# A change to a kernel

A Trainium2 kernel in raw Bass. Each change is traced through the code before it is run; then its result is given, and at the end why.

## The inputs

The reference program's inputs, by name, type and shape:

~~~text
x: float32 [3125, 256]
src: int32 [53125]
dst: int32 [53125]
edge_attr_3: float32 [53125, 3]
L0_gnn_W: float32 [256, 256]
L0_gnn_a_src: float32 [8, 32]
L0_gnn_a_dst: float32 [8, 32]
L0_gnn_edge_W: float32 [256, 3]
L0_gnn_edge_b: float32 [256]
L0_gnn_bias: float32 [256]
L1_gnn_W1l: float32 [256, 256]
L1_gnn_b1l: float32 [256]
L1_gnn_W1r: float32 [256, 256]
L1_gnn_W2l: float32 [256, 256]
L1_gnn_b2l: float32 [256]
L1_gnn_W2r: float32 [256, 256]
L1_gnn_W3l: float32 [256, 256]
L1_gnn_b3l: float32 [256]
L1_gnn_W3r: float32 [256, 256]
L2_gnn_W: float32 [256, 256]
L2_gnn_b: float32 [256]
L3_gnn_W0: float32 [256, 256]
L3_gnn_al0: float32 [4, 64]
L3_gnn_ar0: float32 [4, 64]
L3_gnn_b0: float32 [256]
L3_gnn_W1: float32 [256, 256]
L3_gnn_al1: float32 [4, 64]
L3_gnn_ar1: float32 [4, 64]
L3_gnn_b1: float32 [256]
~~~

## The kernel

This version passes the check below. Parts that the changes do not touch are left out, as marked.

~~~python
import concourse.bass as bass
from concourse import mybir
from contextlib import ExitStack
F32 = mybir.dt.float32
I32 = mybir.dt.int32
BF16 = mybir.dt.bfloat16
F16 = mybir.dt.float16
ALU = mybir.AluOpType
ACT = mybir.ActivationFunctionType
AX = mybir.AxisListType
N, E, D = 3125, 53125, 256
P = 128
FC = D // P
TILES = -(-E // P)
# ... lines 15 to 17 left out
CW = 4 * P
CHUNKS = [(0, P)] + [(lo, CW) for lo in range(P, NPAD, CW)]
NCH = len(CHUNKS)
# ... lines 21 to 23 left out
BIG = 1.0e30
EPS = 1e-5
TW = D + 16
T = 8
NG = TILES // T
SLOTS = T + 1
LINKS = T + 2
# ... lines 31 to 33 left out
ATT = [l for l in range(NL) if LAYERS[l][0] != "sum"]
# ... lines 35 to 44 left out
STORES = [[0, 0]]
for _c in range(NCH * (NL + 1)):
# ... lines 47 to 53 stand in the diff
TABLES_ASIDE = 16 * 4
ASIDE = 16 * 3 * 4
SUM_BUFS = 4
PENS = 3 * P + 1
TQ = TILES // 4
PARTS = 3
LANDED_BEFORE = {l: 16 * T * NG // SUM_BUFS * ATT.index(l) for l in ATT}
PACK = 4
PACKS = TILES // PACK
# ... lines 63 to 65 left out
NCK = -(-PACKS // CP)
CC = 448
WIDTHS = [CC] * (NCK - 1) + [200]
FULL = CP * (NCK - 1)
# ... lines 70 to 73 left out
NQ = ROWS // HQ
# ... lines 75 to 83 left out
def gnn_program(nc, a, out, stop):
    last_stage = NL - 1 if stop is None else stop
    ctx = ExitStack()
    with ctx:
        def sb(name, shape, dt=F32):
            return ctx.enter_context(nc.sbuf_tensor(name, shape, dt))
# ... lines 90 to 102 left out
        bias = sb("bias", [P, 7, FC])
        w_enc = sb("w_enc", [4 * PARTS * PARTS, D], BF16)
        ident = sb("ident", [P, P])
# ... lines 106 to 111 left out
        one = sb("one", [1, 1])
        head_of = {8: sb("head_of8", [8, FC, P]), 4: sb("head_of4", [4, FC, P])}
# ... lines 114 to 139 left out
        high_row = high_rows.rearrange("p (h e) -> p h e", h=2)
        near = sb("near", [P, 2, T, 4 * PARTS], BF16)
# ... lines 142 to 152 stand in the diff
        edge_hot = [low[:, b * T * P:(b + 1) * T * P].rearrange("p (t n) -> p t n", t=T) for b in range(2)]
        edge_sums = low[:, 2 * T * P:2 * T * P + 2 * (9 + D)].rearrange("p (b d) -> p b d", b=2)
# ... lines 155 to 188 left out
        al = sb("al", [P, 64])
        al3 = sb("al3", [P, 64])
# ... lines 191 to 204 stand in the diff
        other_f = sb("other_f", [4, FC])
        part = [rows[:, i * FC * CW:(i + 1) * FC * CW].rearrange("p (f n) -> p f n", f=FC) for i in range(4)]
# ... lines 207 to 211 left out
        def tb(w, b):
            at = 4 * FC * CW + CW + b * 4 * w
            return rows[:, at:at + 4 * w].rearrange("p (k w) -> p k w", k=4)
# ... lines 215 to 219 left out
        pens_of_tile = rT[0:TQ, 1, 640:640 + 4 * PENS].rearrange("p (j w) -> p j w", j=4)
        ps = ctx.enter_context(nc.psum_tensor("ps", [P, 8, 512], F32))
# ... lines 222 to 226 left out
        more_ps = ps[:, 6:8, 0:SPAN]
        alT_ps = ps[0:64, 5, 0:P]
# ... lines 229 to 235 stand in the diff
        gat_ex_ps = [ps[:, 1, b * 4 * T:(b + 1) * 4 * T].rearrange("p (t h) -> p t h", t=T) for b in range(2)]
        gat_max_ps = ps[0:32, 1, 128:256]
# ... lines 238 to 247 left out
        pen_ends = nc.dram_tensor("pen_ends", (2, TILES), F32, kind="Internal").ap()
        adjacency = nc.dram_tensor("adjacency", (NCK * P, ROWS * CC), F16, kind="Internal").ap()
        inverse_degrees = nc.dram_tensor("inverse_degrees", (1, NPAD), F32, kind="Internal").ap()
        pen_rows = nc.dram_tensor("pen_rows", (TILES, PENS), F32, kind="Internal").ap()
# ... lines 252 to 263 left out
        seg_landed = [sem("seg_landed0"), sem("seg_landed1")]
# ... lines 265 to 295 left out
        rescaled = sem("rescaled")
        al_ready = sem("al_ready")
        alT_ready = sem("alT_ready")
        scans_ready = sem("scans_ready")
        last_ready = sem("last_ready")
        carry_ready = sem("carry_ready")
        carryT_ready = sem("carryT_ready")
        shift_ready = sem("shift_ready")
        back_ready = sem("back_ready")
        ex_ready = sem("ex_ready")
        resc_ready = sem("resc_ready")
# ... lines 307 to 347 left out
        class Steps:
# ... lines 349 to 356 left out
            def done(self, ins):
                self.k += 1
                ins.then_inc(self.s, 1)
                return self.base + self.i * self.per + self.k
            def wait(self, at):
                self.eng.wait_ge(self.s, at)
            def then(self, ins):
                self.wait(self.done(ins))
# ... lines 365 to 368 left out
        def wait_alone(eng, s, value):
            eng.wait_ge(s, value)
            eng.sem_inc(passed, 1)
# ... lines 372 to 424 left out
        def src_rows(l, par):
            W = LAYERS[l][2]
            at = par * T * TW
            return rows[:, at:at + T * W].rearrange("p (t w) -> p t w", t=T)
# ... lines 429 to 451 left out
        def tables_landed(eng, l, par, h):
            if l == 0:
                eng.wait_ge(seg_landed[par], SEG_LOADS[l] * (h + 1))
            else:
                eng.wait_ge(gat_seg_landed[par], SEG_LOADS[l] * (NG // SEGS * (l - 5) + h + 1))
# ... lines 457 to 460 left out
        def edge_pe(pe, l, turns, sum_turns):
# ... lines 462 to 468 stand in the diff
            def encode(m, j, h, q):
# ... lines 470 to 474 left out
                for i in range(2):
                    k = 2 * q + i
                    ins = mm(enc_ps[:, i, :], attr[:, par, k * P:(k + 1) * P], w_enc[:, :], start=True, stop=True)
                ins.then_inc(enc_ready, 1)
            def spread(m, j, h, q):
# ... lines 480 to 485 left out
                for i in range(2):
                    k = 2 * q + i
                    ins = mm(ps[:, i, 0:TW], edge_turned[:, par, k, :], spans[:, k, :], start=True, stop=True)
                ins.then_inc(h_ready, 1)
            def turn_scores(n):
                if not (isinstance(n, int) and n == 0):
# ... lines 492 to 516 stand in the diff
                             start=k == 0, stop=k == T - 1)
                return ins
# ... lines 519 to 523 left out
            def turned(par):
                for f in range(FC):
                    nc.tensor.transpose(gat_ps[par][:, f * P:(f + 1) * P], edge_sums[:, par, f * P:(f + 1) * P], ident[:, :])
                return nc.tensor.transpose(edge_den_ps[par], edge_sums[:, par, D:D + 9], ident[:, :])
# ... lines 528 to 541 left out
            def step(g, h, j):
                n = None if is_last(g) else g + 1
                m = None if n is None or is_last(n) else n + 1
                of_m = (m, *next_group(j, h, 2))
                if m is not None:
# ... lines 547 to 550 left out
                if n is not None:
                    turn_scores(n)
# ... lines 553 to 565 stand in the diff
                    spread(*of_m, 3)
                if n is not None:
                    turn_back(n)
                turn_sums(g, j)
                if n is not None:
# ... lines 571 to 575 left out
            spread(1, 1, 0, 0)
            encode(1, 1, 0, 1)
# ... lines 578 to 587 stand in the diff
            gat_loop(pe, step)
        def adjacency_pe(pe):
            mm = nc.tensor.matmul
            pe.wait_ge(row_out, ROWS)
            for j in range(PACKS):
                if j >= 4:
                    pe.wait_ge(adj_copied, 2 * (j - 3))
                for k in range(PACK):
# ... lines 596 to 600 left out
                    for h, (at, end) in enumerate(HALVES):
                        ins = mm(adj_ps[j % 4][:, h, 0:(end - at) * SPAN], lo, hot[:, at * SPAN:end * SPAN],
                                 start=k == 0, stop=k == PACK - 1 and j % CP == 0)
                    ins.then_inc(key_used, 1)
                if j % CP > 0:
                    shared = pe.value_load(place[0:1, j:j + 1], min_val=0, max_val=CC)
                    pe.wait_ge(adj_copied, 2 * j)
                    for h, (at, end) in enumerate(HALVES):
                        of_row = adj_ps[j % 4][:, h, 0:(end - at) * SPAN].rearrange("p (t n) -> p t n", n=SPAN)
                        ins = mm(of_row[:, :, 0:1], ident16[:, :], adj_stage[j // CP % 2][:, at:end, bass.ds(shared, 1)],
# ... lines 611 to 613 left out
        def sum_pe(pe, l, turns, sum_turns):
            mm = nc.tensor.matmul
# ... lines 616 to 649 left out
        def gat_pe(pe, l, turns, sum_turns):
            mm = nc.tensor.matmul
            H = 4
            TH = T * H
# ... lines 654 to 663 left out
            def turn_scores(n):
                wait_alone(pe, al_ready, ag + n + 1)
                nc.tensor.transpose(alT_ps[0:TH, :], al3[:, 0:TH], ident[:, :]).then_inc(alT_ready, 1)
            def turn_back(n):
                wait_alone(pe, shift_ready, ag + n + 1)
                nc.tensor.transpose(back_ps[:, 0:TH], shifted[0:TH, :], ident[0:TH, 0:TH]).then_inc(back_ready, 1)
            def rescales(n, par):
                if not (isinstance(n, int) and n == 0):
                    pe.wait_ge(rescaled, ag + n)
                wait_alone(pe, ex_ready, ag + n + 1)
                mm(gat_resc_ps, head_any[:, :], resc_by_f[par][:, :], start=True, stop=True).then_inc(resc_ready, 1)
# ... lines 675 to 729 left out
        def node_pe(pe, s):
            mm = nc.tensor.matmul
# ... lines 732 to 778 left out
            def spread_rstd(i):
                n = CHUNKS[i][1]
                pe.wait_ge(diag_ready, lb + i + 1)
                mm(ps[:, 2, 0:n], mean_w[:, :], diag[:, 0:n], start=True, stop=True).then_inc(rstd_ready, 1)
# ... lines 783 to 834 left out
        def edge_act(act, l):
            H = 8
            TH = T * H
            def hot(g, par, half):
# ... lines 839 to 845 left out
                for k in range(4 * half, 4 * half + 4):
                    ins = nc.scalar.activation(edge_hot[par][:, k, :], iota[:, 0:P], ACT.Abs, scale=-1.0,
                                               bias=local[:, bass.ds(g * T + k, 1)])
                if half == 1:
                    ins.then_inc(hot_step, 1)
                    act.wait_ge(hot_step, g + 1)
                    nc.scalar.activation(edge_hot[par], edge_hot[par], ACT.Relu, scale=-1.0, bias=unit[:, :]).then_inc(onehot_ready, 1)
            def encoded(m, q):
                at = 4 * m + q
                act.wait_ge(enc_ready, at + 1)
                if not (isinstance(at, int) and at < 2):
                    act.wait_ge(prod_ready, at - 1)
                nc.scalar.activation(enc[:, q % 2, :, :].rearrange("p t (h d) -> p t h d", h=H)[:, :, :, 1:HEAD],
# ... lines 859 to 869 stand in the diff
            def node_sums_out(g, j):
# ... lines 871 to 874 left out
            def step(g, h, j):
                n = None if is_last(g) else g + 1
                m = None if n is None or is_last(n) else n + 1
                b = (j + 1) % SUM_BUFS
                if m is not None:
                    encoded(m, 0)
                    encoded(m, 1)
                if n is not None:
                    hot(n, b % 2, 0)
                if m is not None:
                    encoded(m, 2)
                if n is not None:
                    hot(n, b % 2, 1)
                if m is not None:
                    encoded(m, 3)
                node_sums_out(g, j)
                if n is not None:
# ... lines 892 to 894 left out
            nc.scalar.activation(enc.rearrange("p b t (h d) -> p (b t h) d", h=H)[:, :, 0:1], unit[:, :].unsqueeze(2).broadcast_to([P, 4 * H, 1]), ACT.Copy)
# ... lines 896 to 904 left out
        def gat_act(act, l):
            H = 4
            TH = T * H
            ag, gl = NG * ATT.index(l), NG * (l - 5)
            def hot(g, par):
                act.wait_ge(windows_done, ag + g - 1)
                for k in range(T):
                    ins = nc.scalar.activation(gat_hot[par][:, k, :], iota[:, 0:P], ACT.Abs, scale=-1.0,
                                               bias=local[:, bass.ds(g * T + k, 1)])
                ins.then_inc(hot_step, 1)
                act.wait_ge(hot_step, ag + g + 1)
                nc.scalar.activation(gat_hot[par], gat_hot[par], ACT.Relu, scale=-1.0, bias=unit[:, :]).then_inc(onehot_ready, 1)
            def weights(n, b):
                act.wait_ge(shift_ready, ag + n + 1)
# ... lines 919 to 923 left out
                nc.scalar.activation(src_rows(l, b)[:, :, D:D + H], exponents, ACT.Exp).then_inc(ex_ready, 1)
# ... lines 925 to 973 left out
        def node_act(act, s):
# ... lines 975 to 985 left out
            def stds(i):
                nk = CHUNKS[i][1] // P
                act.wait_ge(var_ready, lb + i + 1)
                nc.scalar.activation(std[:, i % 2, 0:nk], ps[:, 2, 0:nk], ACT.Sqrt, bias=eps[:, :]).then_inc(std_ready, 1)
# ... lines 990 to 1002 left out
            def roots_out(i):
                lo, n = CHUNKS[i]
                if s in ROOT_STAGES and not last:
                    act.wait_ge(root_ready, NCH * ROOT_STAGES.index(s) + i + 1)
                    for f in range(FC):
                        if s < 3:
                            ins = nc.scalar.activation(acc[:, f, lo:lo + n], ps[:, 4 + f, 0:n], ACT.Identity,
                                                       bias=bias[:, s + 1, f:f + 1])
# ... lines 1011 to 1041 left out
                    rows_out(i, 1)
        def edge_dve(dve, l, ch, turns, sum_turns):
# ... lines 1044 to 1050 stand in the diff
                par, turn = pair_of(j, h)
                dve.wait_ge(high_landed[par], 16 * (turn + 1))
                V.tensor_scalar(edge_turned[:, par, :, :].rearrange("p t e -> p (t e)"), high_row[:, par, :], rank[:, 0:1],
                                None, ALU.is_equal).then_inc(edge_turned_ready, 1)
            def products(m, q):
                at = 4 * m + q
                dve.wait_ge(enc_copied, at + 1)
                dve.wait_ge(h_ready, at + 1)
                V.tensor_tensor(prod[:, q % 2, :, :], enc[:, q % 2, :, :], h_ps[:, :, H:TW], ALU.mult).then_inc(prod_ready, 1)
            def reductions(m, q):
                if q == 0 and not (isinstance(m, int) and m == 0):
                    dve.wait_ge(al_ready, m)
                dve.wait_ge(prod_ready, 4 * m + q + 1)
                V.tensor_reduce(grid(al)[:, 2 * q:2 * q + 2, :], prod[:, q % 2, :, :].rearrange("p t (h d) -> p t h d", h=H),
                                AX.X, ALU.add).then_inc(reduced, 1)
            def edge_scores(n, b, h):
# ... lines 1067 to 1073 stand in the diff
                dve.wait_ge(alT_ready, n + 1)
                aT, pn = alT_ps[0:TH, :], pens[0:TH, par, 0:P + 1]
                V.tensor_tensor_scan(fwd[0:TH, :], pn[:, 0:P], aT, -BIG, ALU.add, ALU.max)
# ... lines 1077 to 1102 stand in the diff
                    dve.wait_ge(ex_ready, g + 1)
                x = src_rows(l, b)[:, 4 * half:4 * half + 4, :]
                z = x[:, :, H:TW].rearrange("p t (h d) -> p t h d", h=H)[:, :, :, 1:HEAD]
                V.tensor_tensor(z, z, x[:, :, 0:H].unsqueeze(3).broadcast_to([P, 4, H, D // H]), ALU.mult).then_inc(msg_ready, 1)
            def rescale_node(g, par):
                node = V.value_load(base[0:1, bass.ds(g, 1)], min_val=0, max_val=N)
                if isinstance(g, int) and g == 0:
                    dve.wait_ge(acc_cleared, 1)
# ... lines 1111 to 1119 stand in the diff
                win = acc[:, :, bass.ds(node, P)]
                return V.tensor_tensor(win, win, gat_ps[par].rearrange("p (f n) -> p f n", f=FC), ALU.add)
            def add_group(g, par):
                node = V.value_load(base[0:1, bass.ds(g, 1)], min_val=0, max_val=N)
                dve.wait_ge(added, g + 1)
                dve.wait_ge(rescaled, g + 1)
# ... lines 1126 to 1146 left out
            def step(g, h, j):
                n = None if is_last(g) else g + 1
                m = None if n is None or is_last(n) else n + 1
                of_n, of_x = next_group(j, h, 1), next_group(j, h, 3)
                messages(g, j, 0)
                if m is not None and not is_last(m):
# ... lines 1153 to 1155 left out
                if m is not None:
                    products(m, 0)
                if n is not None:
                    edge_scores(n, *of_n)
                messages(g, j, 1)
                if m is not None:
                    reductions(m, 0)
                if n is not None:
                    scans(n, *of_n)
# ... lines 1165 to 1188 stand in the diff
                reductions(0, q)
            turned_hots(1, 1, 0)
            turned_hots(2, 2, 0)
            products(1, 0)
            edge_scores(0, 0, 0)
# ... lines 1194 to 1203 stand in the diff
            ch.flat()
            gat_loop(dve, step, ch, EDGE_STEPS)
            add_group(NG - 1, 1)
        def adjacency_dve(dve):
            V = nc.vector
            def lo_hots(b):
                if b > 1:
                    dve.wait_ge(key_used, LO_TILES * (b - 1))
                V.tensor_tensor(lo_hot[b % 2], iota16[:, 0:P].unsqueeze(1).broadcast_to([P, LO_TILES, P]),
                                lo_of[:, b * LO_TILES:(b + 1) * LO_TILES].unsqueeze(2).broadcast_to([P, LO_TILES, P]),
# ... lines 1214 to 1221 left out
        def sum_dve(dve, l, turns, sum_turns, more_turns):
# ... lines 1223 to 1227 left out
            for c in range(NCK):
# ... lines 1229 to 1234 left out
                if mean:
                    V.tensor_tensor(weighed[c % 2][:, :, 0:width], summed,
                                    norm[:, bass.ds(node, width)].unsqueeze(1).broadcast_to([P, FC, width]), ALU.mult).then_inc(window_weighed, 1)
# ... lines 1238 to 1242 left out
            def window(w):
                steps = [0]
                def then(ins):
                    steps[0] += 1
                    ins.then_inc(more_step, 1)
                    dve.wait_ge(more_step, more_turns.now() * MORE_STEPS + steps[0])
# ... lines 1249 to 1268 left out
                V.tensor_tensor(more_lo_hot, iota16[:, 0:P].unsqueeze(1).broadcast_to([P, PACK, P]),
                                lo_of[:, bass.ds(j * PACK, PACK)].unsqueeze(2).broadcast_to([P, PACK, P]), ALU.is_equal).then_inc(more_ready, 1)
                at = V.value_load(at_of[0:1, :], min_val=0, max_val=N)
# ... lines 1272 to 1278 left out
                if mean:
                    then(V.tensor_tensor(more_weighed, more_ps, norm[:, bass.ds(at, SPAN)].unsqueeze(1).broadcast_to([P, FC, SPAN]), ALU.mult))
# ... lines 1281 to 1289 left out
        def gat_dve(dve, l, ch, turns, sum_turns):
            V = nc.vector
            H = 4
            TH = T * H
            HL = H * LINKS
            ag, gl = NG * ATT.index(l), NG * (l - 5)
            node_reg = dve.alloc_register(f"node{l}")
            grid = lambda x: x[:, 0:TH].rearrange("p (t h) -> p t h", h=H)
# ... lines 1298 to 1301 left out
            def edge_scores(n, b, h):
                dve.wait_ge(er_ready, gl + n + 1)
                ch.then(V.tensor_reduce(grid(al), er_ps.rearrange("p t k h -> p t h k"), AX.X, ALU.add))
                rows_landed(dve, l, b, h)
                ch.then(V.tensor_tensor(grid(al), grid(al), src_rows(l, b)[:, :, D:D + H], ALU.add))
                V.scalar_tensor_tensor(al3[:, 0:TH], al[:, 0:TH], 0.2, al[:, 0:TH], ALU.mult, ALU.max).then_inc(al_ready, 1)
            def scans(n, j):
                dve.wait_ge(alT_ready, ag + n + 1)
                aT, pn = alT_ps[0:TH, :], gat_pens[j][0:TH, 0:P + 1]
                V.tensor_tensor_scan(fwd[0:TH, :], pn[:, 0:P], aT, -BIG, ALU.add, ALU.max)
                V.tensor_tensor_scan(bwd[0:TH, ::-1], pn[:, 1:P + 1][:, ::-1], aT[:, ::-1], -BIG, ALU.add,
# ... lines 1313 to 1332 stand in the diff
                dve.sem_inc(seg_free, 1)
            def messages(g, b, half):
                if half == 0:
                    dve.wait_ge(ex_ready, ag + g + 1)
                x = src_rows(l, b)[:, 4 * half:4 * half + 4, :]
                V.tensor_tensor(x[:, :, 0:D].rearrange("p t (h d) -> p t h d", h=H), x[:, :, 0:D].rearrange("p t (h d) -> p t h d", h=H),
                                gat_ex_ps[b % 2][:, 4 * half:4 * half + 4, :].unsqueeze(3).broadcast_to([P, 4, H, D // H]), ALU.mult).then_inc(msg_ready, 1)
            def rescale_node(g, par):
                node = V.value_load(base[0:1, bass.ds(g, 1)], min_val=0, max_val=N)
                dve.wait_ge(resc_ready, ag + g + 1)
                dve.wait_ge(added, ag + g + 1)
                col = acc[:, :, bass.ds(node, 1)]
                V.tensor_tensor(col, col, gat_resc_ps.unsqueeze(2), ALU.mult)
                dcol = den[0:H, bass.ds(node, 1)]
                V.tensor_tensor(dcol, dcol, resc_h[par][0:H, :], ALU.mult).then_inc(rescaled, 1)
# ... lines 1348 to 1352 left out
            def add_group(g, par):
                node = V.value_load(base[0:1, bass.ds(g, 1)], min_val=0, max_val=N)
                dve.wait_ge(added, ag + g + 1)
                dve.wait_ge(rescaled, ag + g + 1)
# ... lines 1357 to 1375 left out
            def step(g, h, j):
# ... lines 1377 to 1388 left out
                if n is not None:
                    carried_at = carry(n, b)
# ... lines 1391 to 1403 left out
        def node_dve(dve, s, ch):
# ... lines 1405 to 1424 left out
            def inputs(i):
# ... lines 1426 to 1446 left out
                else:
                    V.tensor_tensor(x, acc[:, :, lo:lo + n], both(norm[:, lo:lo + n]), ALU.mult).then_inc(to_act, 1)
# ... lines 1449 to 1460 left out
            def centred(i):
# ... lines 1462 to 1464 left out
                V.tensor_tensor(x, x, both(ps[:, 3, 0:n]), ALU.subtract).then_inc(c_ready, 1)
            def diagonals(i):
# ... lines 1467 to 1470 left out
                V.scalar_tensor_tensor(diag[:, 0:n].rearrange("p (k n) -> p k n", k=nk),
                                       ident[:, :].unsqueeze(1).broadcast_to([P, nk, P]), float(D),
                                       std[:, i % 2, 4:4 + nk].unsqueeze(2).broadcast_to([P, nk, P]),
                                       ALU.mult, ALU.mult).then_inc(diag_ready, 1)
# ... lines 1475 to 1526 left out
        def _(sp):
# ... lines 1528 to 1561 left out
            sp.dma_start(pen_rows.rearrange("(p j) w -> p j w", j=4), pens_of_tile).then_inc(tables_aside, 16)
            for j in range(2):
                sp.dma_start(pen_ends[j:j + 1, :].rearrange("o (p k) -> (o p) k", k=4), ends_of_tile[:, j, :]).then_inc(tables_aside, 16)
            sp.wait_ge(attr_split, 1)
            for k in range(PARTS):
                for j in range(PARTS):
                    at = 4 * (PARTS * k + j)
                    sp.dma_start(attr_parts[at:at + 4, :].rearrange("c (b n) -> (c b) n", n=ATTR), attr_part[:, k, :]).then_inc(aside, 16)
# ... lines 1570 to 1586 left out
            def load_adjacency(l):
                for c in range(NCK):
                    for q in range(NQ):
                        at = NQ * c + q
                        if c > 0:
                            sp.wait_ge(piece_used, NQ * NCK * (l - 1) + at - NQ + 1)
# ... lines 1593 to 1601 left out
            def edge_tables(x, h, par):
# ... lines 1603 to 1618 left out
                        node = sp.value_load(tile_base[0:1, bass.ds(x * T + k, 1)], min_val=0, max_val=NPAD - P)
                        sp.dma_start(spans[:, k, :], tables[0][bass.ds(node, P), :]).then_inc(span_landed[q], 16)
# ... lines 1621 to 1633 stand in the diff
                kind, H, _ = LAYERS[l]
                def seg(g, j, l=l, H=H):
                    done = NG * ATT.index(l) + 2
                    sp.wait_ge(seg_free, done if isinstance(g, int) else done - SEGS + g + 1)
                    sp.dma_start(gat_high[j], in_tiles[bass.ds(g, 1), :].partition_broadcast(P)).then_inc(gat_seg_landed[j], 16)
                    sp.dma_start(gat_pens[j][0:T * H, :],
                                 pen_rows[bass.ds(g * T, T), :].unsqueeze(1).broadcast_to([T, H, PENS])).then_inc(gat_seg_landed[j], 16)
                    sp.dma_start(gat_pen_row[:, j, :, 1:T + 1],
                                 pen_ends[:, bass.ds(g * T, T)].unsqueeze(1).broadcast_to([2, H, T])).then_inc(gat_seg_landed[j], 16)
# ... lines 1643 to 1663 left out
        def _(pool):
            one_left = Steps(pool, consts)
            one_left.then(nc.gpsimd.memset(ident[:, :], 0.0))
# ... lines 1667 to 1693 left out
            def split_rows(l):
                for i, (lo, n) in enumerate(CHUNKS):
                    nk, b, at = n // P, (NCH * l + i) % 2, lo // P
                    wait_alone(pool, row_out, ROWS * l + at + nk)
# ... lines 1698 to 1702 left out
                    nc.gpsimd.tensor_tensor(to[2], x, to[1], ALU.subtract).then_inc(parts_ready, 1)
# ... lines 1704 to 1746 left out
        def _(pe):
            mm = nc.tensor.matmul
# ... lines 1749 to 1787 left out
        def _(dve):
# ... lines 1789 to 1828 left out
            ends = ((slice(0, FULL), slice(0, NCK - 1), CC), (slice(FULL, PACKS), slice(NCK - 1, NCK), WIDTHS[-1]))
            for of, at, width in ends:
                first, out_of = pack[:, of].rearrange("p (c i) -> p c i", c=at.stop - at.start), more_upto[:, of].rearrange("p (c i) -> p c i", c=at.stop - at.start)
                ch.then(V.tensor_scalar(chunk_node[:, at].unsqueeze(2), first[:, :, 0:1], NPAD - width, None, ALU.min))
                ch.then(V.tensor_tensor(out_of, first, chunk_node[:, at].unsqueeze(2).broadcast_to(list(first.shape)), ALU.subtract))
                ch.then(V.tensor_scalar(unfit[:, of], more_upto[:, of], float(width - SPAN), None, ALU.is_gt))
                ch.then(V.scalar_tensor_tensor(more_upto[:, of], unfit[:, of], 2.0 * NPAD, more_upto[:, of], ALU.mult, ALU.add))
                ch.then(V.tensor_scalar(place[0:1, of], more_upto[0:1, of], float(width), None, ALU.min))
            ch.then(V.scalar_tensor_tensor(by_pack(key), unfit[:, :].unsqueeze(2).broadcast_to([P, PACKS, PACK]), float(KEYS), by_pack(key), ALU.mult, ALU.add))
            dve.sem_inc(keys_ready, 1)
            ch.then(V.tensor_tensor(more_upto[:, :], last_of_pack[:, :], pack[:, :], ALU.subtract))
            ch.then(V.tensor_scalar(whole, more_upto[:, :], 1.0 / SPAN, None, ALU.mult))
            ch.then(V.tensor_copy(more_before[:, :], whole))
            ch.then(V.scalar_tensor_tensor(more_upto[:, :], more_before[:, :], -float(SPAN), more_upto[:, :], ALU.mult, ALU.add))
            for low_end in (0.0, float(SPAN)):
                ch.then(V.scalar_tensor_tensor(more_before[:, :], more_upto[:, :], low_end, more_before[:, :], ALU.is_ge, ALU.add))
            ch.then(V.tensor_scalar(more_before[:, :], more_before[:, :], 1.0, None, ALU.subtract))
            ch.then(V.tensor_tensor(more_before[:, :], more_before[:, :], unfit[:, :], ALU.add))
            ch.then(V.tensor_tensor_scan(more_upto[:, :], more_before[:, :], more_before[:, :], 0.0, ALU.add, ALU.max))
            ch.then(V.tensor_tensor(more_before[:, :], more_upto[:, :], more_before[:, :], ALU.subtract))
# ... lines 1849 to 1851 left out
            ch.then(V.tensor_scalar(first_of_tile.unsqueeze(2), of_tile(dst_by_group)[:, :, 0:1], NPAD - P, None, ALU.min))
            V.tensor_tensor(of_tile(in_tile), of_tile(dst_by_group), first_of_tile.unsqueeze(2).broadcast_to([NG, T, P]), ALU.subtract)
            V.tensor_scalar(tile_at[:, :].unsqueeze(2), seg_of_tile[:, :, 1:2], NPAD - P, 4 * PARTS, ALU.min, ALU.mult)
            V.tensor_scalar(tile_base[:, :], dst_idx[0:1, :], NPAD - P, None, ALU.min)
            for at, x, y in ((0, slice(1, P + 2), slice(0, P + 1)), (P + 1, slice(1, P + 1), slice(0, 1)),
                             (2 * P + 1, slice(1, P + 1), slice(P + 1, P + 2))):
                a, b = seg_of_tile[:, :, x], seg_of_tile[:, :, y]
                ins = V.tensor_tensor(pens_of_tile[:, :, at:at + a.shape[2]], a, b.broadcast_to(list(a.shape)), ALU.not_equal)
            for j, (x, y) in enumerate(((P, 0), (P + 1, 1))):
                ins = V.tensor_tensor(ends_of_tile[:, j, :], seg_of_tile[:, :, x], seg_of_tile[:, :, y], ALU.not_equal)
            V.tensor_tensor(head_any[:, :], head_of[4][:, 0, :], head_of[4][:, 1, :], ALU.add)
# ... lines 1863 to 1876 stand in the diff
            for n in (1, 2):
# ... lines 1878 to 1884 left out
            for l in range(n_edge_layers):
# ... lines 1886 to 1889 left out
                    gat_dve(dve, l, ch, turns, sum_turns)
# ... lines 1891 to 1897 stand in the diff
       + ["dst_groups", "dst_seg", "last_row", "pack_row", "last_pack_row"])
# ... lines 1899 to 1949 left out
~~~

## The check

Each version is built for the chip and then run in the instruction-level simulator with its race detector on. The run must end, and the outputs must be finite and agree with the reference within bounds. A version can fail by a data race, a semaphore race, a deadlock, NaN or inf, wrong values, a read of memory that it has not written, or a refusal by the build. The simulator fills memory that was never written with NaN and refuses most reads of bytes that still belong to an earlier tile.

## Change 1, to the kernel above

~~~diff
--- before.py
+++ after.py
@@ -47,7 +47,7 @@
     _l = _c // NCH
     _in_hbm = 0 if _l in SUMS else 32 if _l in (5, 6) else 16
     STORES.append([v + _in_hbm * (b == _c % 2) for b, v in enumerate(STORES[-1])])
-SEG_LOADS = {0: 48, 5: 48, 6: 48}
+SEG_LOADS = {0: 64, 5: 48, 6: 48}
 SEGS = 4
 ATTR = 4 * PAD_E // P
 HEAD = D // 8 + 1
@@ -142,11 +142,14 @@
         split = sb("split", [P, 2, 4, 4 * PARTS], BF16)
         left = sb("left", [P, 2, 4, 4])
         gat_pen_row = sb("gat_pen_row", [2, SEGS, 4, LINKS])
-        edge_pen_row = sb("edge_pen_row", [1, 4 * 8 * SLOTS])
-        ends_row = sb("ends_row", [32, 4, LINKS])
-        linked = sb("linked", [32, 2 * (4 * LINKS + 2)])
-        carry_of = sb("carry_of", [32, 2 * 32])
-        edge_perm = sb("edge_perm", [65, 2, 8, SLOTS])
+        edge_pen_row = sb("edge_pen_row", [64, 2, 4, LINKS])
+        ends_row = sb("ends_row", [64, 4, LINKS])
+        linked = sb("linked", [64, 2 * (4 * LINKS + 2)])
+        carry_of = sb("carry_of", [64, 2 * 32])
+        head_at8 = sb("head_at8", [64, P])
+        head_sel8 = sb("head_sel8", [64, P])
+        other8 = sb("other8", [64, FC + 1])
+        resc8 = [sb(f"resc8{p}", [64, FC + 1]) for p in range(2)]
         tile_base = sb("tile_base", [1, TILES], I32)
         edge_turned = attr_all.rearrange("p (b t e) -> p b t e", b=2, t=T)
         low = rT[:, :, :].rearrange("p f n -> p (f n)")
@@ -191,14 +194,12 @@
         pens = sb("pens", [64, 2, PENS])
         gat_pens = [pens[:, 0, :], pens[:, 1, :]] + [w_table[1 + j][0:64, :, :].rearrange("p f d -> p (f d)")[:, 0:PENS] for j in range(2)]
         gat_high = [high_row[:, 0, :], high_row[:, 1, :]] + [w_table[3 + j][:, :, :].rearrange("p f d -> p (f d)").bitcast(BF16) for j in range(2)]
-        walks = sb("walks", [65, 2 * P])
+        walks = sb("walks", [64, 2 * P])
         fwd, bwd = walks[:, 0:P], walks[:, P:2 * P]
         segmax = sb("segmax", [64, P])
         shifted = sb("shifted", [64, P])
-        carry_row = sb("carry_row", [1, 2 * (8 * SLOTS + 1)])
-        carry_th = sb("carry_th", [1, 2, 64])
-        rescale = sb("rescale", [8, 1])
-        resc_f = [sb(f"resc_f{p}", [P, FC]) for p in range(2)]
+        rescale = sb("rescale", [64, 1])
+        resc_f = [sb(f"resc_f{p}", [P, FC + 1]) for p in range(2)]
         resc_h = [sb(f"resc_h{p}", [8, 1]) for p in range(2)]
         resc_by_f = [sb(f"resc_by_f{p}", [4, FC]) for p in range(2)]
         head_any = sb("head_any", [4, P])
@@ -229,7 +230,7 @@
         carry_ps = ps[0:64, 5, P:P + 2]
         edge_ps = ps[0:1, 5, 132:276]
         back_ps = ps[:, 5, 320:384]
-        resc_ps = ps[:, 5, 384:384 + FC]
+        resc_ps = ps[:, 5, 384:384 + FC + 1]
         er_ps = ps[:, 4, 0:4 * PARTS * T].rearrange("p (t k h) -> p t k h", t=T, k=PARTS)
         near_ps = [ps[:, 3 * b:3 * b + 3, 0:4 * TQ].rearrange("p c (w q) -> p c w q", w=4) for b in range(2)]
         gat_resc_ps = ps[:, 0, 0:FC]
@@ -462,7 +463,6 @@
             mm = nc.tensor.matmul
             H = 8
             TH = T * H
-            HS = H * SLOTS
             pe.wait_ge(row_out, ROWS * (l + 1))
             pe.wait_ge(tables_aside, TABLES_ASIDE)
             pe.wait_ge(aside, ASIDE + 16)
@@ -492,25 +492,13 @@
                     pe.wait_ge(resc_copied, n)
                 wait_alone(pe, al_ready, n + 1)
                 nc.tensor.transpose(alT_ps[0:TH, :], al3[:, 0:TH], ident[:, :]).then_inc(alT_ready, 1)
-            def edges(n):
-                wait_alone(pe, scans_ready, n + 1)
-                for j, ends in ((0, fwd[0:TH + 1, P - 1:P]), (1, bwd[0:TH + 1, 0:1])):
-                    ins = mm(edge_ps[:, j * HS:(j + 1) * HS], ends, edge_perm[:, j, :, :].rearrange("p h s -> p (h s)"),
-                             start=True, stop=True)
-                ins.then_inc(last_ready, 1)
-            def carries(n):
-                wait_alone(pe, carry_ready, n + 1)
-                for j in range(2):
-                    ins = mm(carry_ps[0:TH, j:j + 1], carry_th[:, j, 0:TH], one[:, :], start=True, stop=True)
-                ins.then_inc(carryT_ready, 1)
             def turn_back(n):
                 wait_alone(pe, shift_ready, n + 1)
                 nc.tensor.transpose(back_ps[:, 0:TH], shifted[0:TH, :], ident[0:TH, 0:TH]).then_inc(back_ready, 1)
             def rescales(n, b):
                 wait_alone(pe, ex_ready, n + 1)
-                for f in range(FC):
-                    ins = mm(resc_ps[:, f:f + 1], head_of[H][:, f, :], resc_h[b % 2][0:H, :], start=True, stop=True)
-                ins.then_inc(resc_ready, 1)
+                mm(resc_ps[:, 0:FC], head_at8[:, :], resc8[b % 2][:, 0:FC], start=True, stop=True)
+                mm(resc_ps[:, FC:FC + 1], head_sel8[:, :], resc8[b % 2][:, FC:FC + 1], start=True, stop=True).then_inc(resc_ready, 1)
             def sum_tiles(par, b, ks):
                 for k in ks:
                     ins = mm(edge_node_ps[par], edge_hot[par][:, k, :], src_rows(l, b)[:, k, 0:TW],
@@ -553,13 +541,9 @@
                 if m is not None:
                     spread(*of_m, 1)
                     encode(*of_m, 2)
-                if n is not None:
-                    edges(n)
                 if m is not None:
                     spread(*of_m, 2)
                     encode(*of_m, 3)
-                if n is not None:
-                    carries(n)
                 sums(g, j, 1, range(4, 6))
                 sum_tiles(j % 2, j, range(6, 8)).then_inc(node_ready, 1)
                 if m is not None:
@@ -578,10 +562,8 @@
             turn_scores(0)
             spread(1, 1, 0, 1)
             encode(1, 1, 0, 2)
-            edges(0)
             spread(1, 1, 0, 2)
             encode(1, 1, 0, 3)
-            carries(0)
             spread(1, 1, 0, 3)
             turn_back(0)
             rescales(0, 0)
@@ -859,11 +841,11 @@
                                      enc_ps.rearrange("p t (h d) -> p t h d", h=H), ACT.Relu).then_inc(enc_copied, 1)
             def weights(n, b):
                 act.wait_ge(shift_ready, n + 1)
-                nc.scalar.activation(resc_h[b % 2][0:H, :], rescale[0:H, :], ACT.Exp)
+                nc.scalar.activation(resc8[b % 2][:, :], other8[:, :], ACT.Exp, bias=rescale[:, :])
                 nc.scalar.activation(src_rows(l, b)[:, :, H:H + 1], unit[:, :].unsqueeze(2).broadcast_to([P, T, 1]), ACT.Copy)
                 act.wait_ge(back_ready, n + 1)
-                nc.scalar.activation(src_rows(l, b)[:, :, 0:H], back_ps[:, 0:TH].rearrange("p (t h) -> p t h", h=H),
-                                     ACT.Exp).then_inc(ex_ready, 1)
+                nc.scalar.activation(src_rows(l, b)[:, :, 0:H].rearrange("p t (b h) -> p t b h", b=2),
+                                     back_ps[:, 0:TH].rearrange("p (b t h) -> p t b h", b=2, t=T), ACT.Exp).then_inc(ex_ready, 1)
             def rescales(n, b):
                 act.wait_ge(resc_ready, n + 1)
                 nc.scalar.activation(resc_f[b % 2][:, :], resc_ps, ACT.Copy).then_inc(resc_copied, 1)
@@ -1044,7 +1026,7 @@
             V = nc.vector
             H = 8
             TH = T * H
-            HS = H * SLOTS
+            HL = 4 * LINKS
             node_reg = dve.alloc_register(f"node{l}")
             grid = lambda x: x[:, 0:TH].rearrange("p (t h) -> p t h", h=H)
             def turned_hots(x, j, h):
@@ -1067,7 +1049,8 @@
                 dve.wait_ge(reduced, 4 * n + 4)
                 rows_landed(dve, l, b, h)
                 ch.then(V.tensor_tensor(grid(al), grid(al), src_rows(l, b)[:, :, 0:H], ALU.add))
-                V.scalar_tensor_tensor(al3[:, 0:TH], al[:, 0:TH], 0.2, al[:, 0:TH], ALU.mult, ALU.max).then_inc(al_ready, 1)
+                x = al[:, 0:TH].rearrange("p (t b h) -> p t b h", b=2, t=T)
+                V.scalar_tensor_tensor(al3[:, 0:TH].rearrange("p (b t h) -> p t b h", b=2, t=T), x, 0.2, x, ALU.mult, ALU.max).then_inc(al_ready, 1)
             def scans(n, j, h):
                 par, turn = pair_of(j, h)
                 tables_landed(dve, l, par, turn)
@@ -1077,26 +1060,23 @@
                 V.tensor_tensor_scan(bwd[0:TH, ::-1], pn[:, 1:P + 1][:, ::-1], aT[:, ::-1], -BIG, ALU.add,
                                      ALU.max).then_inc(scans_ready, 1)
             def carry(n, par):
-                dve.wait_ge(last_ready, n + 1)
-                pr = edge_pen_row[0:1, par * 2 * HS:(par + 1) * 2 * HS]
-                V.tensor_tensor_scan(carry_row[0:1, 0:HS], pr[:, 0:HS], edge_ps[:, 0:HS], -BIG, ALU.add, ALU.max)
-                ch.then(V.tensor_tensor_scan(carry_row[0:1, HS:2 * HS][:, ::-1], pr[:, HS:2 * HS][:, ::-1],
-                                             edge_ps[:, HS:2 * HS][:, ::-1], -BIG, ALU.add, ALU.max))
-                V.tensor_copy(edge_perm[TH:TH + 1, 0, :, 0:1],
-                              carry_row[0:1, 0:HS].rearrange("o (h s) -> o h s", h=H)[:, :, T:SLOTS])
-                into = carry_row[0:1, 0:2 * (HS + 1)].rearrange("o (j x) -> o j x", j=2)[:, :, 0:HS]
-                V.tensor_copy(carry_th[:, :, 0:TH].rearrange("o j (t h) -> o j h t", h=H),
-                              into.rearrange("o j (h s) -> o j h s", h=H)[:, :, :, 0:T]).then_inc(carry_ready, 1)
-            def maxima(n, par):
                 dve.wait_ge(scans_ready, n + 1)
+                ch.done(V.transpose(ends_row.rearrange("p h s -> p s h")[:, 1:T + 1, :], walks[0:TH, P - 1:P + 31]))
                 ch.then(V.tensor_tensor(segmax[0:TH, :], fwd[0:TH, :], bwd[0:TH, :], ALU.max))
-                dve.wait_ge(carryT_ready, n + 1)
+                pr = edge_pen_row[0:34, par, :, :].rearrange("p h s -> p (h s)")
+                ends = ends_row[0:34, :, :].rearrange("p h s -> p (h s)")
+                V.tensor_tensor_scan(linked[0:34, 0:HL], pr, ends, -BIG, ALU.add, ALU.max)
+                ch.then(V.tensor_tensor_scan(linked[0:34, HL:2 * HL][:, ::-1], pr[:, ::-1], ends[:, ::-1], -BIG, ALU.add, ALU.max))
+                V.tensor_copy(ends_row[0:34, :, 0:1], linked[0:34, 0:HL].rearrange("p (h s) -> p h s", h=4)[:, :, T:T + 1])
+                into = linked[:, :].rearrange("p (j x) -> p j x", j=2)[:, :, 0:HL].rearrange("p j (h s) -> p j s h", h=4)
+                return ch.done(V.transpose(carry_of[:, :].rearrange("p (j t h) -> p j t h", j=2, h=4), into[:, :, 0:T, :]))
+            def maxima(n, par, carried_at):
+                ch.wait(carried_at)
                 for j in range(2):
                     ch.then(V.scalar_tensor_tensor(segmax[0:TH, :], pens[0:TH, par, P + 1 + j * P:2 * P + 1 + j * P],
-                                                   carry_ps[0:TH, j:j + 1], segmax[0:TH, :], ALU.add, ALU.max))
+                                                   carry_of[:, 33 * j:33 * j + 1], segmax[0:TH, :], ALU.add, ALU.max))
                 V.tensor_tensor(shifted[0:TH, :], alT_ps[0:TH, :], segmax[0:TH, :], ALU.subtract)
-                V.tensor_scalar(rescale[0:H, :], carry_ps[0:H, 0:1], segmax[0:H, 0:1], 0.0, ALU.subtract,
-                                ALU.min).then_inc(shift_ready, 1)
+                V.tensor_scalar(rescale[:, :], carry_of[:, 0:1], segmax[:, 0:1], 0.0, ALU.subtract, ALU.min).then_inc(shift_ready, 1)
                 dve.sem_inc(seg_free, 1)
             def messages(g, b, half):
                 if half == 0:
@@ -1111,9 +1091,9 @@
                 dve.wait_ge(resc_copied, g + 1)
                 dve.wait_ge(added, g + 1)
                 col = acc[:, :, bass.ds(node, 1)]
-                V.tensor_tensor(col, col, resc_f[par][:, :].unsqueeze(2), ALU.mult)
+                V.tensor_tensor(col, col, resc_f[par][:, 0:FC].unsqueeze(2), ALU.mult)
                 dcol = den[0:H, bass.ds(node, 1)]
-                V.tensor_tensor(dcol, dcol, resc_h[par][0:H, :], ALU.mult).then_inc(rescaled, 1)
+                V.tensor_tensor(dcol, dcol, resc_f[par][0:H, FC:FC + 1], ALU.mult).then_inc(rescaled, 1)
             def add_window(node, par):
                 dwin = den[0:H + 1, bass.ds(node, P)]
                 V.tensor_tensor(dwin, dwin, edge_den_ps[par], ALU.add)
@@ -1165,24 +1145,20 @@
                 if m is not None:
                     products(m, 1)
                 if n is not None:
-                    carry(n, of_n[0] % 2)
+                    carried_at = carry(n, of_n[0] % 2)
                 if m is not None:
                     reductions(m, 1)
                     products(m, 2)
                 if n is not None:
-                    maxima(n, of_n[0] % 2)
+                    maxima(n, of_n[0] % 2, carried_at)
                 if m is not None:
                     reductions(m, 2)
                 rescale_node(g, j % 2)
                 if m is not None:
                     products(m, 3)
                     reductions(m, 3)
-            edge_row = edge_perm[TH:TH + 1, :, :, :]
-            V.memset(fwd[TH:TH + 1, :], 1.0)
-            V.memset(bwd[TH:TH + 1, :], 1.0)
-            ch.then(V.memset(edge_row, 0.0))
-            ch.then(V.memset(edge_row[:, 0, :, 0:1], -BIG))
-            ch.then(V.memset(edge_row[:, 1, :, T:SLOTS], -BIG))
+            V.memset(linked[:, :], 0.0)
+            ch.then(V.memset(ends_row[:, :, :], -BIG))
             turned_hots(0, 0, 0)
             for q in range(4):
                 products(0, q)
@@ -1194,10 +1170,10 @@
             reductions(1, 0)
             scans(0, 0, 0)
             products(1, 1)
-            carry(0, 0)
+            carried_at = carry(0, 0)
             reductions(1, 1)
             products(1, 2)
-            maxima(0, 0)
+            maxima(0, 0, carried_at)
             reductions(1, 2)
             products(1, 3)
             reductions(1, 3)
@@ -1313,20 +1289,20 @@
                                      ALU.max).then_inc(scans_ready, 1)
             def carry(n, j):
                 dve.wait_ge(scans_ready, ag + n + 1)
-                ch.done(V.transpose(ends_row.rearrange("p h s -> p s h")[:, 1:T + 1, :], walks[0:TH, P - 1:P + 31]))
+                ch.done(V.transpose(ends_row[0:TH, :, :].rearrange("p h s -> p s h")[:, 1:T + 1, :], walks[0:TH, P - 1:P + 31]))
                 ch.then(V.tensor_tensor(gat_max_ps, fwd[0:TH, :], bwd[0:TH, :], ALU.max))
                 pr = gat_pen_row[:, j, :, :].rearrange("p h s -> p (h s)")
                 ends = ends_row[0:2, :, :].rearrange("p h s -> p (h s)")
                 V.tensor_tensor_scan(linked[0:2, 0:HL], pr, ends, -BIG, ALU.add, ALU.max)
                 ch.then(V.tensor_tensor_scan(linked[0:2, HL:2 * HL][:, ::-1], pr[:, ::-1], ends[:, ::-1], -BIG, ALU.add, ALU.max))
                 V.tensor_copy(ends_row[0:2, :, 0:1], linked[0:2, 0:HL].rearrange("p (h s) -> p h s", h=H)[:, :, T:T + 1])
-                into = linked[:, :].rearrange("p (j x) -> p j x", j=2)[:, :, 0:HL].rearrange("p j (h s) -> p j s h", h=H)
-                return ch.done(V.transpose(carry_of[:, :].rearrange("p (j t h) -> p j t h", j=2, h=H), into[:, :, 0:T, :]))
+                into = linked[0:TH, :].rearrange("p (j x) -> p j x", j=2)[:, :, 0:HL].rearrange("p j (h s) -> p j s h", h=H)
+                return ch.done(V.transpose(carry_of[0:TH, :].rearrange("p (j t h) -> p j t h", j=2, h=H), into[:, :, 0:T, :]))
             def maxima(n, at, carried_at):
                 ch.wait(carried_at)
                 for j, into in ((0, gat_max_ps), (1, segmax[0:TH, :])):
                     ch.then(V.scalar_tensor_tensor(into, gat_pens[at][0:TH, P + 1 + j * P:2 * P + 1 + j * P],
-                                                   carry_of[:, 33 * j:33 * j + 1], gat_max_ps, ALU.add, ALU.max))
+                                                   carry_of[0:TH, 33 * j:33 * j + 1], gat_max_ps, ALU.add, ALU.max))
                 V.tensor_tensor(shifted[0:TH, :], alT_ps[0:TH, :], segmax[0:TH, :], ALU.subtract)
                 V.tensor_scalar(rescale[0:H, :], carry_of[0:H, 0:1], segmax[0:H, 0:1], 0.0, ALU.subtract,
                                 ALU.min).then_inc(shift_ready, 1)
@@ -1621,13 +1597,11 @@
                 if early and x == 0:
                     store_adjacency(range(NCK - 1, NCK))
                 sp.wait_ge(seg_free, x + 1)
-                sp.dma_start(pens[0:T * 8, par, :], pen_rows[bass.ds(x * T, T), :].unsqueeze(1).broadcast_to([T, 8, PENS])
-                             ).then_inc(seg_landed[par], 16)
                 for j in range(2):
-                    at = (2 * par + j) * 8 * SLOTS
-                    sp.dma_start(edge_pen_row[0:1, at:at + 8 * SLOTS].rearrange("o (h s) -> o h s", h=8)[:, :, 1 - j:SLOTS - j],
-                                 pen_ends[j:j + 1, bass.ds(x * T, T)].unsqueeze(1).broadcast_to([1, 8, T])
+                    sp.dma_start(pens[32 * j:32 * j + 32, par, :], pen_rows[bass.ds(x * T, T), :].unsqueeze(1).broadcast_to([T, 4, PENS])
                                  ).then_inc(seg_landed[par], 16)
+                    sp.dma_start(edge_pen_row[32 * j:32 * j + 2, par, :, 1:T + 1],
+                                 pen_ends[:, bass.ds(x * T, T)].unsqueeze(1).broadcast_to([2, 4, T])).then_inc(seg_landed[par], 16)
             for l in ATT:
                 if l >= n_edge_layers:
                     break
@@ -1863,14 +1837,18 @@
             ch.then(V.tensor_tensor(other_f[:, :].unsqueeze(2), head_of[4][:, :, 0:1], head_of[4][:, :, P - 1:P], ALU.max))
             V.tensor_copy(ident16[:, :], ident[:, :])
             V.memset(gat_pen_row[:, :, :, :], -BIG)
-            V.memset(edge_perm[:, :, :, :], 0.0)
-            V.memset(edge_pen_row[:, :], -BIG)
+            V.memset(edge_pen_row[:, :, :, :], -BIG)
+            V.memset(head_at8[:, :], 0.0)
+            V.memset(head_sel8[:, :], 0.0)
+            ch.then(V.memset(other8[:, :], 0.0))
+            for b in range(2):
+                V.tensor_copy(head_at8[32 * b:32 * b + 4, :], head_of[8][0:4, 0, :])
+                V.tensor_copy(head_sel8[32 * b:32 * b + 4, 4 * b:4 * b + 4], ident[0:4, 0:4])
+                V.memset(other8[32 * b:32 * b + 32, 1 - b:2 - b], -BIG)
             ch.then(ins)
             V.tensor_scalar(other_f[:, :], other_f[:, :], -1.0, BIG, ALU.add, ALU.mult)
             V.tensor_scalar(ends_of_tile, ends_of_tile, -BIG, None, ALU.mult)
             ch.then(V.tensor_scalar(pens_of_tile, pens_of_tile, -BIG, None, ALU.mult))
-            for j in range(2):
-                ch.then(V.tensor_copy(edge_perm[0:64, j, :, 1 - j:SLOTS - j], ident[0:64, 0:64].rearrange("p (t h) -> p h t", t=T)))
             dve.sem_inc(tables_ready, 1)
             dve.wait_ge(loaded, LOADED)
             dve.wait_ge(built_pe, 2)
@@ -1891,7 +1869,7 @@
                 else:
                     sum_dve(dve, l, turns, sum_turns, more_turns)
                 node_dve(dve, l, ch)
-EDGE_STEPS = 4 * 5
+EDGE_STEPS = 4 * 7
 GAT_STEPS = 4 * 8
 INS = (["xT", "src_idx", "dst_idx", "base_row", "biases", "w_edge", "attrT"] + [f"w_table{s}" for s in range(NL)]
        + ["w_root1", "w_root2", "w_root3"] + [f"{n}{s}" for s in (0, 5, 6) for n in ("w_out", "score_cols")]
~~~

### Trace

1. The diff in order.
 - `SEG_LOADS[0]` goes from 48 to 64.
 - `edge_pen_row` becomes [64,2,4,LINKS]. `ends_row`, `linked` and `carry_of` grow from 32 to 64 partitions. `head_at8`, `head_sel8`, `other8` and `resc8` are new.
 - `walks` has 64 rows, `rescale` is [64,1], `resc_f` has FC+1 columns, and `carry_row`, `carry_th` and `edge_perm` go.
 - `resc_ps` spans bank 5 columns 384 to 386.
 - In `edge_pe`, `edges` and `carries` go and `rescales` becomes two matmuls.
 - In `edge_act`, `weights` writes `resc8` and reads `back_ps` in (b t h) order.
 - In `edge_dve`, `al3` is written in (b t h) order; `carry`, `maxima`, `rescale_node` and the setup change.
 - `gat_dve` slices its operands to TH rows.
 - The SP loads are split into two halves, the constants change, and `EDGE_STEPS` becomes 28.

2. SP count. Per segment, j = 0, 1 issues a pens load and an edge_pen_row load, so 4 DMAs × 16 = 64, which matches `SEG_LOADS[0]`. `tables_landed` waits for 64·(h+1), the full count for that parity. The pens destination is 32 partitions from a source [T=8, 4, PENS], so row 32b+4t+h holds tile t. The edge_pen_row destination is [2, 4, T] at partitions 32j and 32j+1, from `pen_ends[:, x*T..]`. The shapes agree.

3. Layout of `al3`. The input `(t b h)` has t=8, b=2, h=4, and the view is p t b h. The output column is 32b+4t+h, viewed `p t b h`. Transposed, alT row 32b+4t+h matches the pens rows. On the way back, `back_ps` viewed "(b t h) -> t b h" feeds `src_rows[:, :, 0:H]` viewed `t b h`, so head = 4b+h. This is consistent with `al`.

4. `carry`: `V.transpose` of `walks[0:64, P-1:P+31]`, which is 64×32. VectorE transposes in 32×32 blocks. The source block b holds rows 32b..32b+31 and columns 127..158, namely fwd column 127 and bwd columns 0..30. If blocks stay in their own partitions for a 64×32 operand, output partition 32b+c, free r, holds source row 32b+r, column c. Thus partition 32b is the fwd ends and 32b+1 is bwd column 0. The output view `p s h` [64, 8, 4] places r=4t+h at slot t+1, head h. Does the grid change shape for 64 partitions? The Trainium skill describes independently transposed 32×32 blocks; a [64,32] operand has one block column, and input and output are both [64,32], so only the per-block reading fits the shape.

5. Scans over partitions 0:34 with HL = 4·LINKS = 40. Are rows 2..31 written? `ends_row` has all 64 partitions set to -BIG by the edge setup, then slots 1..8 come from the transpose (finite fwd/bwd values). `edge_pen_row` is set to -BIG everywhere, while the loads fill only rows 32j and 32j+1. So rows 2..31 scan finite values with -BIG penalties. Can -BIG accumulate to infinity? state+pen, with max against ends: ends slots 1..8 are finite, and slots 0 and 9 start at -BIG. Each step is max(state - 1e30, end), so state never falls below its end and stays at or above -1e30. Finite.

6. `ends_row` slot 0 is copied from `linked` slot T=8 for rows 0:34. Row 32b gets the forward carry. In the forward scan, slot s gives max(carry[s-1]+pen[s], ends[s]); slot T is the carry to the next group. `into` is the `linked` slots 0..7 for j=0 and, for j=1, an offset of half the row. `linked` width is 2·(40+2)=84, so half is 42. But the scan for j=1 writes `linked[:, HL:2*HL]` = columns 40..79, whereas `into` reads 42..81. A shift of 2: j=1 slot index s of `into` is column 42+4-... With (h s) layout, h·10+s read at 42+10h+s is the bwd scan at index 10h+s+2, i.e. slot s+2. Tile t sits at slot t+1, so the next tile's carry is slot t+2. Right for backward. For j=0, tile t reads slot t, the previous tile. Right. For h=3, s=7: 42+37=79, inside the written range; columns 80..83 are zeroed. The final tile reads slot 9, the -BIG end.

7. Second transpose. Input `into[:, :, 0:T, :]` is [64, 2, 8, 4], 64 columns, so two blocks across and two down; the output `carry_of` [64, 64] has (j t h). Per block, the output of row-block b, column-block j holds, at partition 32b+r, free 32j+c, the input row 32b+c, column 32j+r. The j=0 carry for tile row r is input row 32b+0: free 0. The j=1 carry is input row 32b+1, column block 1: free 32+1 = 33. `carry_of[:, 33*j]` matches. Would a 64×64 operand swap block positions? The gat code that passes uses 32×64 and the same in-place blocks; the Trainium skill says a grid of independently transposed blocks. The reading is the same. Rows 34..63 of `linked` are zero from the setup, rows 2..31 finite. Finite throughout.

8. Ordering inside `carry`. `ch.done(transpose)`, then `ch.then(segmax)` waits for both counts if the chain completes in order. The forward scan is followed by `ch.then` on the reverse scan. The forward scan itself carries no increment; the `tensor_copy` reads its `linked[0:34, 0:HL]` after a wait on the reverse scan. The gat carry has that same shape, and VectorE is a strict FIFO with a later instruction awaited. The copy to slot 0 also comes after both scans have read `ends`. The transpose `done` follows the copy; it reads `linked`, not `ends_row`.

9. The step count. Per step: edge_scores has one visible `ch.then`. Carry has done, then, then, done = 4. Maxima has two. Total 7, and `EDGE_STEPS = 4*7`. Before: 1+1+1+2=5, matching 4·5. Does `ch.wait(carried_at)` cross a `flat`? Both calls lie within one step, so no.

10. `maxima` ends: `rescale` reads carry_of[:,0:1] and segmax[:,0:1] on 64 rows, after `ch.then`. `weights` computes exp(other8 + rescale) → `resc8[64, 3]`. `other8` columns: zeros, then rows 32b..32b+31 get -BIG at column 1-b, so column f=b and column 2 stay live. For row 32b+h (t=0), column b is the rescale of head 4b+h. For other rows rescale is min(..,0), so the exponential is at most 1. `head_at8` copies `head_of[8][0:4, 0, :]` to both halves: heads 0..3 in channels 0..127. Heads 4..7 in f=1 need the same pattern shifted, and D/8=32 channels per head makes it identical. `head_sel8` row 32b+i selects output 4b+i; the other rows are zero. resc_ps column 2, rows 0..7 is right; rows 8.. are zero.

11. The `other8` columns -BIG: exp(-1e30) = 0. The memsets of -BIG come after `ch.then(memset other8)`. The copies into `head_at8` and `head_sel8` follow their memsets, with that `ch.then` between. They read `head_of[8]` and `ident`; the neighbouring `other_f` line reads `head_of[4]` and `ident16` reads `ident`, so `ident` is waited; the fill of `head_of[8]` is in unseen lines. `edge_pen_row`'s memset precedes `tables_ready`, but the last copies carry no increment; `ch.then` lines follow them.

12. WAR on `resc8`: weights(n, b) writes parity b%2, last read by rescales(n-2) on TensorE; ACT waited `resc_ready` n-1 in its own `rescales`. `other8` is constant. `resc_f` written by ACT for n is read by rescale_node(n) on VectorE; the reuse at n+2 sits behind `shift_ready`. rescale_node reads column FC under `resc_copied`. `resc_h` in the edge layer is no longer used. `resc_ps` shares bank 5 with alT and back: the PE writes `resc_ps` after `ex_ready`, while VectorE may read `alT_ps` only in scans(n) and maxima(n), done before `shift_ready`. turn_scores(n) waits `resc_copied` n, so the ACT read is over. Scans for n+1 need alT(n+1), later still.

13. Removed `edges`/`carries` waits. PE waited `scans_ready` and `carry_ready`; now turn_back waits `shift_ready`, which implies them. `scans_ready` is met on VectorE itself. gat uses `ag + n` for `scans_ready`, with ag = NG·1 after the edge layer, still incremented once per group. `last_ready`, `carry_ready` and `carryT_ready` have no other printed users in the gat code.

14. `gat_dve` after the edge layer. The -BIG reset of `ends_row` slot 0 is in the unseen setup of gat. If that setup memsets whole tensors it covers 64 rows. `resc_h` and `rescale[0:H]` there remain within shape. `segmax` in edge maxima reads 64 rows, all written.

15. Operand rules: two SBUF inputs starting in different quadrants? In `carry` all start at 0. `head_at8[32:36] <- head_of[8][0:4]` is a single input copy. The `mm` operands with 64 rows start at partition 0. PSUM writes are fp32, start 0. The [64,1] bias pointer on ACT is legal.

16. Forecast. The riskiest access is the 64-partition transpose pair with `carry_of[:, 33 * j:33 * j + 1]`. It closes through `into` at offset 42, the per-block transposition and `ch.wait(carried_at)`. Every count balances (64, 28) and every new buffer is filled before use on the printed lines. The remaining doubt is in the unseen gat setup and the fill of `head_of[8]`. A pass is expected.

Verdict before the run: it passes the check (chance of passing: 77 in 100).

### Result

The version was refused by the build.

~~~text
AssertionError: scalar_tensor_tensor: out lowers to [[64, 128], [4, 8], [32, 2], [1, 4]], which has 3 free dimensions of more than one element; the compiler back end takes at most two besides the partition dimension (contiguous dimensions merge: slice or rearrange the operand so that they do, or issue one scalar_tensor_tensor per outer index) (the compiler back end: "ScalarTensorTensor instruction requires 2D or 3D inputs")
  line 1761, in gnn_program: @block.vector
  line 1866, in _: edge_dve(dve, l, ch, turns, sum_turns)
  line 1169, in edge_dve: edge_scores(0, 0, 0)
  line 1053, in edge_scores: V.scalar_tensor_tensor(al3[:, 0:TH].rearrange("p (b t h) -> p t b h", b=2, t=T), x, 0.2, x, ALU.mult, ALU.max).then_inc(al_ready, 1)
~~~

## Trying a fix

The build refuses `V.scalar_tensor_tensor` in `edge_scores`. Its output `al3` in `p t b h` order lowers to 128 partitions and the free pairs [4, 8], [32, 2], [1, 4]. Those are tile, half and head. Tile step 4, half step 32 and head step 1 cannot merge in that order, so three free dimensions remain where this instruction takes two. Change 1 set this off by replacing the flat `al3[:, 0:TH]` write. A repair must keep column 32b+4t+h with two dimensions per operand: one instruction per half does so, the second incrementing `al_ready`. Separately, the setup attaches `ch.then(ins)` late to an instruction issued before `other_f`. Its increment lets the wait after `memset(other8)` pass without that memset, although overlapping writes follow. That call therefore moves above the memset.

~~~diff
--- before.py
+++ after.py
@@ -1050,6 +1050,8 @@
                 rows_landed(dve, l, b, h)
                 ch.then(V.tensor_tensor(grid(al), grid(al), src_rows(l, b)[:, :, 0:H], ALU.add))
-                x = al[:, 0:TH].rearrange("p (t b h) -> p t b h", b=2, t=T)
-                V.scalar_tensor_tensor(al3[:, 0:TH].rearrange("p (b t h) -> p t b h", b=2, t=T), x, 0.2, x, ALU.mult, ALU.max).then_inc(al_ready, 1)
+                for i in range(2):
+                    x = grid(al)[:, :, 4 * i:4 * i + 4]
+                    ins = V.scalar_tensor_tensor(al3[:, 32 * i:32 * i + 32].rearrange("p (t h) -> p t h", t=T), x, 0.2, x, ALU.mult, ALU.max)
+                ins.then_inc(al_ready, 1)
             def scans(n, j, h):
                 par, turn = pair_of(j, h)
@@ -1841,4 +1843,5 @@
             V.memset(head_at8[:, :], 0.0)
             V.memset(head_sel8[:, :], 0.0)
+            ch.then(ins)
             ch.then(V.memset(other8[:, :], 0.0))
             for b in range(2):
@@ -1846,5 +1849,4 @@
                 V.tensor_copy(head_sel8[32 * b:32 * b + 4, 4 * b:4 * b + 4], ident[0:4, 0:4])
                 V.memset(other8[32 * b:32 * b + 32, 1 - b:2 - b], -BIG)
-            ch.then(ins)
             V.tensor_scalar(other_f[:, :], other_f[:, :], -1.0, BIG, ALU.add, ALU.mult)
             V.tensor_scalar(ends_of_tile, ends_of_tile, -BIG, None, ALU.mult)
~~~

Each half now writes 32 adjacent columns of `al3` and reads eight runs of four from `al`, so two free dimensions suffice. `al_ready` still rises once per group and the chain's 28 steps stay. Moving `ch.then(ins)` keeps the setup's total and makes the memset's wait count it. The remaining risk is a fault the refusal hid: the 64-partition transposes, the three-dimensional `back_ps` read, or a left-out line that still names a removed buffer. A pass is more likely than not. Chance of passing: 72 in 100.

The patched version passed the check.

The run confirms that the build accepts both half writes and that the result passes; the patched version was not run on a chip. The patch cures the refusal and keeps the (b t h) order, at the price of a second VectorE instruction per group and an earlier wait on `ins` in the setup. The moved `ch.then(ins)` was not run alone, so its need is not proven. Calling it directly after the `ends_of_tile` loop would also serve.

## Why change 1 failed

The message itself gives the rule that decides: `scalar_tensor_tensor` takes at most two free dimensions, counted after merging. Two neighbours of more than one element merge only when the outer step equals the inner step times its count. The input `x` merges into one run of 64; only the output offends. The setup's rule: a wait for a count guards only the instructions without which that count cannot be reached.

On a chip. The build refuses this version, so no program exists and nothing reaches a chip.

The trace in hindsight. Step 3 took up the faulty view of `al3` but checked only which element goes where. Step 15, on operand rules, checked quadrants, start partitions and dtype, and never counted the free dimensions of the rearranged operand. It was assumed that a view that indexes correctly is a legal operand.

Step 11 is also false in accepting `ch.then(memset other8)` as the barrier before the copies into `head_at8` and `head_sel8`. It counted the calls in text order and did not ask where `ins` was issued: `ins` and the `other_f` instruction can supply both increments for which that wait counts. The overlapping VectorE writes are then unordered, likely a data race; the patched version moves the call, and no run tested the setup without that move.

To carry over. When a change moves a layout permutation into an instruction's operand, write out the step and count of every free dimension, merge what is contiguous, and compare what remains with the limit of that instruction: `scalar_tensor_tensor` takes two.
